# A change to a kernel

A Trainium2 kernel in raw Bass. Each change is traced through the code before it is run; then its result is given, and at the end why.

## The inputs

From the reference program:

~~~python
kernel_name = 'mk_adaln_d1_jaxref_r8_4649f5'
~~~

The reference program's inputs, by name, type and shape:

~~~text
L0_attn_x: float32 [4, 512, 256]
L0_attn_attn_norm_w: float32 [256]
L0_attn_ffn_norm_w: float32 [256]
L0_attn_w_qkv: float32 [768, 256]
L0_attn_w_o: float32 [256, 256]
L0_attn_w_up: float32 [1024, 256]
L0_attn_w_down: float32 [256, 512]
L0_ffn_Wg: float32 [704, 256]
L0_ffn_Wu: float32 [704, 256]
L0_ffn_Wd: float32 [256, 704]
L0_ffn_Wr: float32 [8, 256]
L0_ffn_Ag: float32 [8, 16, 256]
L0_ffn_Bg: float32 [8, 704, 16]
L0_ffn_Au: float32 [8, 16, 256]
L0_ffn_Bu: float32 [8, 704, 16]
L0_ffn_Ad: float32 [8, 16, 704]
L0_ffn_Bd: float32 [8, 256, 16]
L0_c: float32 [4, 256]
L0_wmod: float32 [256, 1536]
~~~

## The kernel

This version passes the check below. Parts that the changes do not touch are left out, as marked.

~~~python
from contextlib import ExitStack
import numpy as np
import concourse.bass as bass
from concourse import mybir
ALU = mybir.AluOpType
ACT = mybir.ActivationFunctionType
F32 = mybir.dt.float32
F32R = mybir.dt.float32r
BF16 = mybir.dt.bfloat16
AX_X = mybir.AxisListType.X
P = 128
B, S, D = 4, 512, 256
KT = D // P
HEADS, HD = 32, 8
BLOCK = S // 4
INTER = 512
# ... lines 17 to 23 left out
GH = 4
HALF = HEADS // 2
GQ = HALF // GH
BLOCKS = S // BLOCK
UNITS = 2 * BLOCKS
AHEAD = 2
PARTS = 3
MROW = PARTS * 32
KS = MROW + GH
# ... lines 33 to 35 left out
TAIL = DFF - FULL
# ... lines 37 to 43 left out
    places, at = {}, 0
# ... lines 45 to 57 left out
    for kt in range(KT):
# ... lines 59 to 72 left out
    pieces, at = [], 0
    for _, src, run in KEPT_RUNS:
# ... lines 75 to 92 left out
    def __init__(self, sem, per_row, before=0):
        self.sem, self.per_row, self.before = sem, per_row, before
    def count(self, row, k, ahead=0):
        return row * self.per_row + (self.before + k + ahead * self.per_row)
# ... lines 97 to 102 left out
def adaln_kernel(nc, x, smalls, wmod, wsplit, wplain, consts, masks, out):
    with ExitStack() as ctx:
        def sb(name, shape, dt=F32):
            return ctx.enter_context(nc.sbuf_tensor(name, shape, dt))
        def signal(name, per_row, before=0):
            return Signal(ctx.enter_context(nc.semaphore(name)), per_row, before)
        w_hi = sb("w_hi", [P, TAIL + SPLIT_COLS], F32R)
        w_lo = sb("w_lo", [P, TAIL + SPLIT_COLS], F32R)
        w_plain = sb("w_plain", [P, PLAIN_COLS])
        const = sb("const", [P, CONST_COLS])
        mask = sb("mask", [P, 3, P], BF16)
# ... lines 114 to 121 stand in the diff
        n_hi = sb("n_hi", [P, KT, S], F32R)
        n_lo = sb("n_lo", [P, KT, S], F32R)
        q_st = sb("q_st", [P, HEADS // GH, S], F32R)
        with nc.sbuf_tensor("k_f", [P, HEADS // GH, S], F32) as k_f:
# ... lines 126 to 132 left out
        arena = sb("arena", [P, 10, S])
        with nc.sbuf_tensor("tile_f", [P, 16, S], F32) as tile_f:
# ... lines 135 to 146 left out
        bank = ctx.enter_context(nc.psum_tensor("bank", [P, 8, S], F32))
        def hi_lo(name):
            at = KEPT[name]
            width = SPLIT[name][1] if name in SPLIT else KT * P
            return w_hi[:, at:at + width], w_lo[:, at:at + width]
        def plain(name):
            at, width = PLAIN[name]
            return w_plain[:, at:at + width]
        def con(name):
            at, width = CONST[name]
            return const[:, at:at + width]
        xc = arena[:, 0:2, :]
        sq = arena[:, 2:4, :]
        v_sb = arena[:, 4:6, :].rearrange("p a (b f) -> p (a b) f", b=2)
        ctx_n = arena[:, 6:8, :]
# ... lines 162 to 165 left out
        silu_out = [arena[:, 2 + i, :] for i in range(2)]
# ... lines 167 to 171 left out
        x_res = tile_f[:, 12:14, :]
# ... lines 173 to 176 left out
        q_ex = [arena_r[:, 4 * i:4 * i + 4, :].rearrange("p g (h s) -> p g h s", h=GH) for i in range(2)]
# ... lines 178 to 195 left out
        tail_stacked = signal("tail_stacked", 0)
        cond_ready = signal("cond_ready", 0)
# ... lines 198 to 204 stand in the diff
                ("std_ready", 2), ("rstd_ready", 2), ("rstd_spread", 2), ("scaled", KT), ("shifted", 1),
# ... lines 206 to 212 stand in the diff
        qk_copied = signal("qk_copied", 4)
        swapped = signal("swapped", 4)
# ... lines 215 to 218 left out
        rope_lo = signal("rope_lo", 4)
# ... lines 220 to 229 left out
        max_done = signal("max_done", 2 * UNITS)
        max_t = signal("max_t", UNITS)
        max_rows = signal("max_rows", UNITS)
        s2_ready = signal("s2_ready", 2 * UNITS)
        exp_done = signal("exp_done", 2 * UNITS)
# ... lines 235 to 241 stand in the diff
        gate_ready = signal("gate_ready", MT)
        up_silu = signal("up_silu", MT)
# ... lines 244 to 266 left out
        ff_prod = signal("ff_prod", FT * VARIANTS)
        ff_hi = signal("ff_hi", FT * VARIANTS)
# ... lines 269 to 275 stand in the diff
        fills = [("s1", 0), ("s1", 1), ("t", 0), ("s1", 2), ("s1", 3), ("t", 1)]
        slot_of = dict(zip(fills, (0, 1, 0, 1, 0, 1)))
        for u in range(UNITS):
            for a in range(2):
                fills += [("s2", 2 * u + a)] + ([("s1", 2 * (u + AHEAD) + a)] if u + AHEAD < UNITS else [])
# ... lines 281 to 285 left out
        def slot(fill):
            at = (2, 4, 0)[slot_of[fill]]
# ... lines 288 to 293 stand in the diff
            tile, step = P // 4, GH * P // 4 + HD
            flat = v_ex[:].rearrange("p j c -> p (j c)")
            whole = flat[:, 0:(GQ - 1) * step + (GH - 1) * tile + HD]
            return bass.AP(whole.tensor, whole.offset, [whole.ap[0], [step, GQ], [tile, GH], [1, HD]])
# ... lines 298 to 302 left out
        def tile_stacked(engine, row, i, ahead):
            engine.wait_ge(stacked[i].sem, stacked[i].count(row, PARTS * GQ * 16, ahead))
        def half_stacked(engine, row, half, ahead):
            for i in (2 * half, 2 * half + 1):
                if i == 3 and row + ahead == 0:
                    engine.wait_ge(first_stacked.sem, PARTS * GQ * 16)
                else:
                    engine.wait_ge(stacked[i].sem, stacked[i].count(row, PARTS * GQ * 16, ahead))
        def stack_parts(engine, i, parts, done=None):
            half, is_k = i // 2, i % 2
            hi, lo = rope_hl[i]
            dest = k_st if is_k else q_st
            for part in parts:
                src = lo if part == (1 if is_k else 2) else hi
                for gq in range(GQ):
                    engine.dma_start(dest[32 * part:32 * part + 32, half * GQ + gq, :].bitcast(F32),
                                     src[32 * gq:32 * gq + 32, :].bitcast(F32))\
                        .then_inc((done or stacked[i]).sem, 16)
        def stack_tile(engine, row, i, ahead):
# ... lines 322 to 326 left out
            engine.wait_ge(rope_lo.sem, rope_lo.count(row, i + 1, ahead))
# ... lines 328 to 336 left out
        def _(sp):
# ... lines 338 to 369 left out
            def highs_back(i):
                half, is_k = i // 2, i % 2
                dest, stack_of = (k_high, k_st) if is_k else (q_high, q_st)
                for gq in range(GQ):
                    src = stack_of[0:32, half * GQ + gq, :]
# ... lines 375 to 411 left out
        def _(pool):
# ... lines 413 to 424 left out
            def spread_keys(row, u, ahead):
                blk, half = u % BLOCKS, u // BLOCKS
                if u in (0, BLOCKS):
                    tile = high_back[2 * half + 1]
                    pool.wait_ge(tile.sem, tile.count(row, GQ * 16, ahead))
                if u >= 2:
                    pool.wait_ge(s1_ready.sem, s1_ready.count(row, 2 * (u - 1), ahead))
                elif ahead:
                    pool.wait_ge(s1_ready.sem, s1_ready.count(row, 2 * UNITS))
                else:
                    pool.wait_ge(high_back[1].sem, GQ * 16)
# ... lines 436 to 439 left out
            def spread_queries(row, u, ahead):
                blk, half = u % BLOCKS, u // BLOCKS
                if u in (0, BLOCKS):
                    tile = stacked[2 * half]
                    pool.wait_ge(tile.sem, tile.count(row, PARTS * GQ * 16, ahead))
                if u >= 2:
# ... lines 446 to 454 stand in the diff
            def spread_values(row, u, ahead):
                blk, half = u % BLOCKS, u // BLOCKS
# ... lines 457 to 460 left out
                elif ahead:
                    pool.wait_ge(pv_done.sem, pv_done.count(row, 2 * UNITS))
                values = v_sb[:, blk, half * P:(half + 1) * P].rearrange("p (g j d) -> p g j d", g=GQ, d=HD)
                nc.gpsimd.tensor_tensor(value_places(), values,
                                        con("one").unsqueeze(2).unsqueeze(3).broadcast_to([P, GQ, GH, HD]),
                                        ALU.mult).then_inc(v_spread.sem, 1)
# ... lines 467 to 473 left out
            def row_steps(row, last):
# ... lines 475 to 483 left out
                if not last:
# ... lines 485 to 489 left out
                    pool.wait_ge(rope_lo.sem, rope_lo.count(row, 4, 1))
# ... lines 491 to 511 left out
            spread_values(0, 0, 0)
            pool.wait_ge(rope_done.sem, 4)
# ... lines 514 to 519 stand in the diff
        @block.scalar
        def _(act):
            act.wait_ge(small_loaded.sem, 16)
            nc.scalar.activation(act_c[:], small[:, 2 * KT:], ACT.Silu).then_inc(cond_ready.sem, 1)
            nc.scalar.preload_act_table(ACT.Sqrt)
# ... lines 525 to 528 left out
            def high_parts(i):
                half, is_k = i // 2, i % 2
                nc.scalar.copy((k_high if is_k else q_high)[:, half, :], rope_hl[i][0].bitcast(F32))\
                    .then_inc(high_back[i].sem, GQ * 16)
            def squares(norm, n, src):
                for t in range(KT):
                    last = nc.scalar.activation(sq[:, t, :], src[:, t, :], ACT.Square)
                last.then_inc(norm.sq_ready.sem, 1)
            def deviation(norm, row, n, ahead):
# ... lines 538 to 554 stand in the diff
                if i >= 2:
                    act.wait_ge(swapped.sem, swapped.count(row, i - 1, ahead))
# ... lines 557 to 564 left out
            def rms_highs(norm, row, ahead):
                for t in range(KT):
                    act.wait_ge(norm.rms_normed.sem, norm.rms_normed.count(row, t + 1, ahead))
                    nc.scalar.copy(n_hi[:, t, :], xc[:, t, :]).then_inc(norm.n_hi_ready.sem, 1)
            def second_norm_highs(row):
# ... lines 570 to 581 stand in the diff
                copy_qk(row, 0, 1)
                nc.scalar.preload_act_table(ACT.Sqrt)
                act.wait_ge(rest.centred.sem, rest.centred.count(row, 1))
                squares(rest, 1, xc)
# ... lines 586 to 598 left out
            def max_to_rows(row, u, ahead):
                blk, half = u % BLOCKS, u // BLOCKS
                act.wait_ge(max_t.sem, max_t.count(row, u + 1, ahead))
                src = slot(("t", u))[MROW:KS, 0, :].rearrange("p (g s) -> p g s", s=P)
# ... lines 603 to 611 left out
            def row_steps(row, last):
                for u in range(UNITS):
                    for a in range(2):
# ... lines 615 to 624 left out
                        else:
                            nc.scalar.activation(prob[a], scores, ACT.Exp, scale=SCALE).then_inc(exp_done.sem, 1)
                        if row == n == 0:
                            max_to_rows(0, 1, 0)
                    if u == 0:
                        act.wait_ge(out_ready.sem, out_ready.count(row, 0))
                        act.wait_ge(front.shifted.sem, front.shifted.count(row, 1))
                        nc.scalar.copy(h[:], h_next[:]).then_inc(h_moved.sem, 1)
# ... lines 633 to 645 left out
                nc.scalar.preload_act_table(ACT.Sqrt)
                for t in range(KT):
# ... lines 648 to 653 stand in the diff
                act.wait_ge(rest.rstd_spread.sem, rest.rstd_spread.count(row, 1))
                nc.scalar.copy(mlp_rstd, bank[:, rest.where, :]).then_inc(mlp_rstd_ready.sem, 1)
                for m in range(MT):
# ... lines 657 to 659 left out
                    nc.scalar.activation(silu_out[m % 2], gate_scaled[m % 2], ACT.Silu).then_inc(up_silu.sem, 1)
# ... lines 661 to 670 left out
                nc.scalar.activation(l_exp[:], l_exp[:], ACT.Exp).then_inc(l_exp_done.sem, 1)
# ... lines 672 to 696 left out
                act.wait_ge(rest.n_lo_ready.sem, rest.n_lo_ready.count(row, 2 * KT))
# ... lines 698 to 720 left out
                for n in range(4, len(FF_STEPS)):
# ... lines 722 to 724 left out
                    else:
                        gate_silu(n)
# ... lines 727 to 732 stand in the diff
            front_squares(0, 0, 0)
            deviation(front, 0, 0, 0)
# ... lines 735 to 758 left out
            act.wait_ge(rope_lo.sem, 2)
# ... lines 760 to 768 left out
        def _(dve):
            nc.vector.memset(eps_col[:], EPS).then_inc(zeroed.sem, 1)
# ... lines 771 to 777 stand in the diff
                                        AX_X, ALU.add).then_inc(heads_known.sem, 1)
                dve.wait_ge(heads_known.sem, 1)
                nc.vector.tensor_reduce(head_of[:], head_sums[:].rearrange("p g h -> p h g"), AX_X, ALU.add)\
                    .then_inc(heads_known.sem, 1)
            def front_columns():
                dve.wait_ge(mod_ready.sem, 1)
                cols = slice(0, 2 * KT)
                nc.vector.tensor_copy(mod_all[:, cols, :], mod_ps(0)[:, cols, :]).then_inc(mod_steps.sem, 1)
                dve.wait_ge(mod_steps.sem, 1)
                part = mod_all[:, KT:2 * KT, :]
                nc.vector.tensor_scalar(part, part, 1.0, None, ALU.add).then_inc(mod_steps.sem, 1)
                dve.wait_ge(mod_steps.sem, 2)
            def other_columns_copied():
                dve.wait_ge(mod_ready.sem, 2)
                cols = slice(2 * KT, 6 * KT)
                nc.vector.tensor_copy(mod_all[:, cols, :], mod_ps(0)[:, cols, :]).then_inc(mod_steps.sem, 1)
            def other_columns():
                dve.wait_ge(mod_steps.sem, 3)
                part = mod_all[:, 4 * KT:5 * KT, :]
                nc.vector.tensor_scalar(part, part, 1.0, None, ALU.add).then_inc(mod_steps.sem, 1)
                for n, c in enumerate((2, 5)):
                    part = mod_all[:, c * KT:(c + 1) * KT, :]
                    sign = gate_tmp[:, n * KT * B:(n + 1) * KT * B].rearrange("p (t b) -> p t b", b=B)
                    nc.vector.tensor_scalar(sign, part, 0.0, 2.0, ALU.is_ge, ALU.mult).then_inc(mod_steps.sem, 1)
                    dve.wait_ge(mod_steps.sem, 5 + 4 * n)
                    nc.vector.scalar_tensor_tensor(part, part, -1.0, part, ALU.mult, ALU.max).then_inc(mod_steps.sem, 1)
                    dve.wait_ge(mod_steps.sem, 6 + 4 * n)
                    nc.vector.tensor_scalar(part, part, 0.25, None, ALU.max).then_inc(mod_steps.sem, 1)
                    dve.wait_ge(mod_steps.sem, 7 + 4 * n)
                    nc.vector.scalar_tensor_tensor(part, sign, -1.0, part, ALU.add, ALU.mult).then_inc(mod_steps.sem, 1)
# ... lines 808 to 822 left out
            def centre(norm, row, ahead, to, src):
                dve.wait_ge(norm.mean_ready.sem, norm.mean_ready.count(row, 1, ahead))
                for t in range(KT):
                    last = nc.vector.tensor_tensor(to[:, t, :], src[:, t, :], bank[:, norm.where, :], ALU.subtract)
                last.then_inc(norm.centred.sem, 1)
# ... lines 828 to 837 stand in the diff
                    dve.wait_ge(norm.n_hi_ready.sem, norm.n_hi_ready.count(row, n * KT + t + 1, ahead))
                    nc.vector.tensor_tensor(n_lo[:, t, :], xc[:, t, :], n_hi[:, t, :].bitcast(F32), ALU.subtract)\
                        .then_inc(norm.n_lo_ready.sem, 1)
# ... lines 841 to 859 stand in the diff
                n_lows(front, row, 0, ahead)
            def rope_sin(row, i, ahead):
                dve.wait_ge(swapped.sem, swapped.count(row, i + 1, ahead))
                if i >= 2:
                    dve.wait_ge(rope_lo.sem, rope_lo.count(row, i - 1, ahead))
# ... lines 865 to 871 left out
            def rope_low(row, i, ahead):
                dve.wait_ge(rope_hi.sem, rope_hi.count(row, i + 1, ahead))
                nc.vector.tensor_tensor(rope_hl[i][1], roped[:, i % 2, :], rope_hl[i][0].bitcast(F32),
                                        ALU.subtract).then_inc(rope_lo.sem, 1)
            def second_keys():
                dve.wait_ge(high_back[1].sem, GQ * 16)
                dve.wait_ge(k_spread.sem, 1)
                nc.vector.tensor_tensor(k_wide[:, 1], k_high[:, 0, P:2 * P].bitcast(F32)
                                        .unsqueeze(1).broadcast_to([P, GH, P]),
                                        head_of[:].unsqueeze(2).broadcast_to([P, GH, P]), ALU.mult)\
                    .then_inc(k_spread.sem, 1)
            def front_rope(row):
                centre(rest, row, 0, xc, h)
# ... lines 885 to 891 stand in the diff
                rope_low(row, 1, 1)
# ... lines 893 to 896 left out
            def unit_max(row, u, ahead):
                if u:
                    dve.wait_ge(max_t.sem, max_t.count(row, u, ahead))
                for a in range(2):
                    n = 2 * u + a
                    dve.wait_ge(s1_ready.sem, s1_ready.count(row, n + 1, ahead))
                    nc.vector.tensor_reduce(neg_max[:, 2 * a:2 * a + 2, MROW:KS],
                                            slot(("s1", n)).rearrange("p a (h s) -> p a h s", s=P),
# ... lines 905 to 912 stand in the diff
                    dve.wait_ge(pv_done.sem, pv_done.count(row, 2 * u + 2))
                    if u == 0:
                        dve.wait_ge(stored.sem, stored.count(row, 0))
                    else:
                        dve.wait_ge(ctx_done.sem, ctx_done.count(row, u))
# ... lines 918 to 921 left out
                    last.then_inc(ctx_done.sem, 1)
                for u in range(UNITS):
                    if not is_last and u == 5:
                        variance(0, row)
                    if u + AHEAD < UNITS:
                        unit_max(row, u + AHEAD, 0)
                    if row == 0 and u == 2:
                        chunk_low(LATE_CHUNK)
# ... lines 930 to 953 stand in the diff
                    dve.wait_ge(up_ready.sem, up_ready.count(row, m + 1))
                    if m >= 2:
                        dve.wait_ge(up_silu.sem, up_silu.count(row, m - 1))
                    nc.vector.tensor_tensor(gate_scaled[m % 2], mlp_rstd, bank[:, up_bank(m, 0), :], ALU.mult)\
# ... lines 958 to 967 left out
                if not is_last:
# ... lines 969 to 989 stand in the diff
                    front_rope(row)
# ... lines 991 to 1052 left out
                def ff_product(n):
# ... lines 1054 to 1060 left out
                    up = bank[:, 3 + 2 * (m % 2), :] if width == P else bank[TAIL:P, 2 + 2 * (m % 2), :]
# ... lines 1062 to 1088 left out
                if not is_last:
                    unit_max(row, 0, 1)
                for k in range(2):
# ... lines 1092 to 1111 stand in the diff
            other_columns_copied()
            other_columns()
# ... lines 1114 to 1128 left out
            rope_sin(0, 3, 0)
            unit_max(0, 0, 0)
# ... lines 1131 to 1138 stand in the diff
        @block.tensor
        def _(pe):
            def normed(w, width, cols, to, high_ready=None, low_ready=None):
                wh, wl = w
# ... lines 1143 to 1152 left out
            def mean(norm, row, ahead):
                pe.wait_ge(x_loaded.sem, x_loaded.count(row, 16, ahead))
                if ahead:
                    pe.wait_ge(out_ready.sem, out_ready.count(row, 0))
# ... lines 1157 to 1159 left out
                last.then_inc(norm.mean_ready.sem, 1)
# ... lines 1161 to 1166 left out
            def mean_squares(norm, row, n, ahead):
                pe.wait_ge(norm.sq_ready.sem, norm.sq_ready.count(row, n + 1, ahead))
                for kt in range(KT):
                    for j in range(S // P):
                        for c in range(0, P, 32):
                            last = nc.tensor.matmul(bank[c:c + 32, norm.where, j:j + 1],
                                                    sq[:, kt, j * P + c:j * P + c + 32], con("mean")[:, 0:1],
                                                    start=kt == j == 0, stop=kt == KT - 1, skip_group_check=True)
                last.then_inc(norm.square_mean.sem, 1)
            def spread_rstd(norm, row, n, ahead):
# ... lines 1177 to 1181 left out
                last.then_inc(norm.rstd_spread.sem, 1)
# ... lines 1183 to 1188 left out
            def project_qk(row, i, ahead, high_ready=None, low_ready=None):
                first = (i // 2) * P + (i % 2) * D
                if i >= 2:
                    pe.wait_ge(qk_copied.sem, qk_copied.count(row, i - 1, ahead))
                normed(hi_lo("qk"), 2 * D, slice(first, first + P), bank[:, 3 + i % 2, :], high_ready,
                       low_ready)\
                    .then_inc(qk_proj.sem, 1)
            def project_v(i):
                wv = hi_lo("v")
                for blk in (2 * i, 2 * i + 1):
                    to = bank[:, 7 if i == 0 else 1, (blk % 2) * D:(blk % 2 + 1) * D]
                    for kt in range(KT):
                        rows = slice(kt * S + blk * P, kt * S + (blk + 1) * P)
                        feats = slice(kt * D, (kt + 1) * D)
                        nh = n_hi[:].rearrange("p t s -> p (t s)")[:, rows]
                        nl = n_lo[:].rearrange("p t s -> p (t s)")[:, rows]
                        nc.tensor.matmul(to, nl, wv[0][:, feats], start=kt == 0, stop=False)
                        nc.tensor.matmul(to, nh, wv[1][:, feats], start=False, stop=False)
                        last = nc.tensor.matmul(to, nh, wv[0][:, feats], start=False, stop=kt == KT - 1)
                last.then_inc(v_proj.sem, 1)
            def front_projections(row):
                def high_ready(kt):
                    pe.wait_ge(front.n_hi_ready.sem, front.n_hi_ready.count(row, kt + 1, 1))
                def low_ready(kt):
                    pe.wait_ge(front.n_lo_ready.sem, front.n_lo_ready.count(row, kt + 1, 1))
                second_mean(row, 0)
                project_qk(row, 0, 1, high_ready, low_ready)
# ... lines 1216 to 1225 stand in the diff
                swap(row, 2, 1)
            def fill(row, kind, n, ahead):
# ... lines 1228 to 1245 left out
            def scores_for_max(row, n, ahead):
                u, a = n // 2, n % 2
                blk, half = u % BLOCKS, u // BLOCKS
                if a == 0:
                    pe.wait_ge(k_spread.sem, k_spread.count(row, u + 1, ahead))
                    if u in (0, BLOCKS):
                        tile = high_back[2 * half]
                        pe.wait_ge(tile.sem, tile.count(row, GQ * 16, ahead))
# ... lines 1254 to 1271 left out
            def row_steps(row, is_last):
                def shifted_scores(n):
                    u, a = n // 2, n % 2
                    blk, half = u % BLOCKS, u // BLOCKS
# ... lines 1276 to 1289 left out
                def contexts(n):
                    u, a = n // 2, n % 2
                    if a == 0:
# ... lines 1293 to 1295 left out
                        else:
                            pe.wait_ge(out_ready.sem, out_ready.count(row, 0))
                    halves = u + AHEAD >= UNITS and a == 0
                    if halves:
                        pe.wait_ge(exp_half.sem, exp_half.count(row, u + AHEAD - UNITS + 1))
                    else:
                        pe.wait_ge(exp_done.sem, exp_done.count(row, n + 1))
                    for j in range(2):
                        if halves and j:
                            pe.wait_ge(exp_done.sem, exp_done.count(row, n + 1))
                        for kind in range(2):
                            for hh in range(GH):
# ... lines 1308 to 1310 left out
                                last = nc.tensor.matmul(tile, weights, prob[a][:, at:at + P],
                                                        start=a == j == kind == 0, stop=a == j == 1,
                                                        skip_group_check=True)
# ... lines 1314 to 1317 left out
                for u in range(UNITS):
# ... lines 1319 to 1327 left out
                    if not is_last:
                        if u == 2:
                            mean(front, row, 1)
                        elif u == 4:
# ... lines 1332 to 1363 stand in the diff
                    if m == 0:
                        mean_squares(rest, row, 0, 0)
                if not is_last:
                    spread_rstd(front, row, 1, 1)
                pe.wait_ge(hidden_done.sem, hidden_done.count(row, 3))
                pe.wait_ge(x1_ready.sem, x1_ready.count(row, KT))
# ... lines 1370 to 1383 left out
                def ffn_high(kt):
                    pe.wait_ge(rest.n_hi_ready.sem, rest.n_hi_ready.count(row, KT + kt + 1))
                def ffn_low(kt):
                    pe.wait_ge(rest.n_lo_ready.sem, rest.n_lo_ready.count(row, KT + kt + 1))
# ... lines 1388 to 1434 left out
                def lora(m, v):
# ... lines 1436 to 1440 left out
                    for i, (name, where) in enumerate(zip(("bg", "bu"), gate_banks[m % 2])):
                        wh, wl = hi_lo(name)
# ... lines 1443 to 1445 left out
                        if i and m == FT - 1:
                            wh, wl = w_hi[:, 0:2 * TAIL], w_lo[:, 0:2 * TAIL]
# ... lines 1448 to 1452 left out
                def down(m, v):
# ... lines 1454 to 1457 left out
                    if v == 0:
                        wh, wl = hi_lo("wd")
                        places = [(bank[:, 6 + t, :], slice(m * D + t * P, m * D + (t + 1) * P)) for t in range(KT)]
                    else:
                        wh, wl = hi_lo("ad")
# ... lines 1463 to 1507 left out
                if not is_last:
                    pe.wait_ge(ff_prod.sem, ff_prod.count(row, len(FF_STEPS)))
                    scores_for_max(row, 1, 1)
                down(FT - 1, 1)
# ... lines 1512 to 1521 stand in the diff
                    for kt in range(KT):
                        for r in range(0, P, 32):
                            at = kt * 6 * D + c * P + r
# ... lines 1525 to 1540 left out
            def high_ready(kt):
                pe.wait_ge(front.n_hi_ready.sem, kt + 1)
            def low_ready(kt):
                pe.wait_ge(front.n_lo_ready.sem, kt + 1)
# ... lines 1545 to 1580 left out
def _constants():
# ... lines 1582 to 1589 left out
    head = np.zeros((P, GH))
    for part in range(PARTS):
# ... lines 1592 to 1595 left out
    before = np.tile((np.arange(E)[None, :] < np.arange(E)[:, None]).reshape(1, -1), (P, 1))
# ... lines 1597 to 1600 left out
def kernel(**inputs):
# ... lines 1602 to 1613 left out
    plain = {"o": _tiles(a["attn_w_o"]), "down": _tiles(a["attn_w_down"]),
             "bd": a["ffn_Bd"].transpose(0, 2, 1).reshape(E * R, D), "r": _tiles(a["ffn_Wr"])}
# ... lines 1616 to 1636 left out
~~~

## The check

Each version is built for the chip and then run in the instruction-level simulator with its race detector on. The run must end, and the outputs must be finite and agree with the reference within bounds. A version can fail by a data race, a semaphore race, a deadlock, NaN or inf, wrong values, a read of memory that it has not written, or a refusal by the build. The simulator fills memory that was never written with NaN and refuses most reads of bytes that still belong to an earlier tile.

## Change 1, to the kernel above

~~~diff
--- before.py
+++ after.py
@@ -114,8 +114,7 @@
         small = sb("small", [P, 2 * KT + KT * B])
         act_c = sb("act_c", [P, KT * B])
         mod_all = sb("mod_all", [P, 6 * KT, B])
-        mod = sb("mod", [P, 6 * KT])
-        front_mod = sb("front_mod", [P, 2 * KT])
+        begun = sb("begun", [P, 1])
         gate_tmp = sb("gate_tmp", [P, 2 * KT * B])
         h_next = sb("h_next", [P, KT, S])
         h = sb("h", [P, KT, S])
@@ -198,7 +197,6 @@
         mod_ready = signal("mod_ready", 0)
         mod_steps = signal("mod_steps", 0)
         zeroed = signal("zeroed", 0)
-        mod_row = signal("mod_row", 1)
         front, rest = [Norm(
             [signal(f"{name}_{what}", per_row) for what, per_row in (
                 ("mean_ready", 1), ("centred", 1), ("sq_ready", 2), ("square_mean", 2),
@@ -206,7 +204,6 @@
                 ("rms_normed", KT), ("n_hi_ready", inputs * KT), ("n_lo_ready", inputs * KT))],
             sb(f"{name}_std", [P, S // P]), sb(f"{name}_rstd", [P, S // P]), where)
             for name, inputs, where in (("front", 1, 7), ("rest", 2, 2))]
-        front_mod_ready = signal("front_mod_ready", 1)
         h_moved = signal("h_moved", 1)
         res_loaded = signal("res_loaded", 16)
         qk_proj = signal("qk_proj", 4)
@@ -235,7 +232,7 @@
         den_done = signal("den_done", UNITS)
         pv_done = signal("pv_done", 2 * UNITS)
         ctx_done = signal("ctx_done", UNITS)
-        o_proj = signal("o_proj", KT)
+        o_proj = signal("o_proj", 2 * KT)
         x1_ready = signal("x1_ready", KT)
         up_ready = signal("up_ready", MT)
         mlp_rstd_ready = signal("mlp_rstd_ready", 1)
@@ -269,7 +266,7 @@
         ff_lo = signal("ff_lo", FT * VARIANTS)
         ff_used = signal("ff_used", FT * VARIANTS - 2)
         z_ready = signal("z_ready", 2)
-        z_steps = signal("z_steps", 3)
+        z_steps = signal("z_steps", 2)
         y_ready = signal("y_ready", 1)
         out_ready = signal("out_ready", 1, before=1)
         stored = signal("stored", 16, before=16)
@@ -288,6 +285,10 @@
             return bank[:, at:at + 2, :]
         def up_bank(m, part):
             return (3, 5, 0, 3)[m] + part
+        def columns(row, c):
+            return mod_all[:, c * KT:(c + 1) * KT, row:row + 1].rearrange("p c b -> p (c b)")
+        def out_bank(half, t):
+            return bank[:, ((0, 1), (2, 5))[half][t], 0:S // 2]
         def mod_ps(where):
             return bank[:, where, 0:6 * KT * B].rearrange("p (c b) -> p c b", b=B)
         def value_places():
@@ -446,9 +447,7 @@
                     pool.wait_ge(s2_ready.sem, s2_ready.count(row, 2 * (u - 1)))
                 pool.wait_ge(max_rows.sem, max_rows.count(row, u + 1, ahead))
                 src = q_st[0:KS, half * GQ:(half + 1) * GQ, blk * P:(blk + 1) * P].bitcast(F32)
-                nc.gpsimd.tensor_tensor(q_ex[u % 2][0:KS, :, 0, :], src,
-                                        con("head")[0:KS, 0:1].unsqueeze(2).broadcast_to([KS, GQ, P]), ALU.mult)
-                for hh in range(1, GH):
+                for hh in range(GH):
                     last = nc.gpsimd.tensor_scalar(q_ex[u % 2][0:KS, :, hh, :], src,
                                                    con("head")[0:KS, hh:hh + 1], 1.0, ALU.mult, ALU.mult)
                 last.then_inc(q_spread.sem, 1)
@@ -514,6 +513,7 @@
             spread_queries(0, 0, 0)
             pool.wait_ge(k_spread.sem, 2)
             spread_keys(0, 2, 0)
+            pool.wait_ge(rope_lo.sem, 4)
             unit_begun(0, 1, 0)
             for row in range(B):
                 row_steps(row, row == B - 1)
@@ -538,17 +538,17 @@
                 act.wait_ge(norm.square_mean.sem, norm.square_mean.count(row, n + 1, ahead))
                 nc.scalar.activation(norm.std[:], bank[:, norm.where, 0:S // P], ACT.Sqrt, bias=eps_col[:])\
                     .then_inc(norm.std_ready.sem, 1)
-            def shift(norm, row, ahead, to, src, columns):
+            def shift(norm, row, ahead, to, src, shifts):
                 for t in range(KT):
                     act.wait_ge(norm.scaled.sem, norm.scaled.count(row, t + 1, ahead))
-                    last = nc.scalar.activation(to[:, t, :], src[:, t, :], ACT.Identity, bias=columns[:, t:t + 1])
+                    last = nc.scalar.activation(to[:, t, :], src[:, t, :], ACT.Identity, bias=shifts[:, t:t + 1])
                 last.then_inc(norm.shifted.sem, 1)
                 act.wait_ge(norm.shifted.sem, norm.shifted.count(row, 1, ahead))
             def front_squares(row, n, ahead):
                 if n == 0:
                     act.wait_ge(front.centred.sem, front.centred.count(row, 1, ahead))
                 else:
-                    shift(front, row, ahead, h_next, h_next, front_mod[:, 0:KT])
+                    shift(front, row, ahead, h_next, h_next, columns(row + ahead, 0))
                 squares(front, n, h_next)
             def copy_qk(row, i, ahead):
                 act.wait_ge(qk_proj.sem, qk_proj.count(row, i + 1, ahead))
@@ -570,12 +570,12 @@
                 for t in range(KT):
                     act.wait_ge(rest.scaled.sem, rest.scaled.count(row, t + 1))
                     nc.scalar.activation(n_hi[:, t, :], xc[:, t, :], ACT.Identity,
-                                         bias=mod[:, 3 * KT + t:3 * KT + t + 1]).then_inc(rest.n_hi_ready.sem, 1)
+                                         bias=columns(row, 3)[:, t:t + 1]).then_inc(rest.n_hi_ready.sem, 1)
             def second_norm_shift(row):
                 for t in range(KT):
                     act.wait_ge(rest.n_lo_ready.sem, rest.n_lo_ready.count(row, KT + t + 1))
                     last = nc.scalar.activation(xc[:, t, :], xc[:, t, :], ACT.Identity,
-                                                bias=mod[:, 3 * KT + t:3 * KT + t + 1])
+                                                bias=columns(row, 3)[:, t:t + 1])
                 last.then_inc(rest.shifted.sem, 1)
             def front_projections(row):
                 rms_highs(front, row, 1)
@@ -648,6 +648,8 @@
                     act.wait_ge(x1_ready.sem, x1_ready.count(row, t + 1))
                     nc.scalar.activation(n_hi[:, t, :], h[:, t, :], ACT.Identity, scale=small[:, KT + t:KT + t + 1])\
                         .then_inc(rest.n_hi_ready.sem, 1)
+                if not last:
+                    act.wait_ge(front.square_mean.sem, front.square_mean.count(row, 2, 1))
                 squares(rest, 0, h)
                 deviation(rest, row, 0, 0)
                 nc.scalar.preload_act_table(ACT.Silu)
@@ -727,6 +729,7 @@
                         product_high(n - 1)
                 product_high(len(FF_STEPS) - 1)
                 if not last:
+                    nc.scalar.preload_act_table(ACT.Exp)
                     for u in range(AHEAD):
                         max_to_rows(row, u, 1)
             act.wait_ge(zeroed.sem, 1)
@@ -771,7 +774,7 @@
             for w in (w_hi, w_lo):
                 nc.vector.memset(w[:, 0:TAIL].bitcast(F32), 0.0).then_inc(tail_stacked.sem, 1)
             nc.vector.memset(l_max[:], 0.0).then_inc(stored.sem, 16)
-            nc.vector.memset(mod[:], 0.0).then_inc(out_ready.sem, 1)
+            nc.vector.memset(begun[:], 0.0).then_inc(out_ready.sem, 1)
             def head_columns():
                 dve.wait_ge(const_loaded.sem, 16)
                 nc.vector.tensor_reduce(head_sums[:], con("ident").rearrange("p (g h d) -> p g h d", h=GH, d=HD),
@@ -828,10 +831,10 @@
             def inverse(norm, row, n, ahead):
                 dve.wait_ge(norm.std_ready.sem, norm.std_ready.count(row, n + 1, ahead))
                 nc.vector.reciprocal(norm.rstd[:], norm.std[:]).then_inc(norm.rstd_ready.sem, 1)
-            def scale(norm, row, n, ahead, to, src, columns, done):
+            def scale(norm, row, n, ahead, to, src, factors, done):
                 dve.wait_ge(norm.rstd_spread.sem, norm.rstd_spread.count(row, n + 1, ahead))
                 for t in range(KT):
-                    nc.vector.scalar_tensor_tensor(to[:, t, :], src[:, t, :], columns[:, t:t + 1],
+                    nc.vector.scalar_tensor_tensor(to[:, t, :], src[:, t, :], factors[:, t:t + 1],
                                                    bank[:, norm.where, :], ALU.mult, ALU.mult).then_inc(done.sem, 1)
             def n_lows(norm, row, n, ahead):
                 for t in range(KT):
@@ -841,19 +844,15 @@
             def second_norm_lows(row):
                 for t in range(KT):
                     dve.wait_ge(rest.n_hi_ready.sem, rest.n_hi_ready.count(row, KT + t + 1))
-                    nc.vector.scalar_tensor_tensor(n_lo[:, t, :], xc[:, t, :], mod[:, 3 * KT + t:3 * KT + t + 1],
+                    nc.vector.scalar_tensor_tensor(n_lo[:, t, :], xc[:, t, :], columns(row, 3)[:, t:t + 1],
                                                    n_hi[:, t, :].bitcast(F32), ALU.add, ALU.subtract)\
                         .then_inc(rest.n_lo_ready.sem, 1)
             def variance(n, row):
                 dve.wait_ge(front.square_mean.sem, front.square_mean.count(row, n + 1, 1))
                 nc.vector.tensor_scalar(front.std[:], bank[:, front.where, 0:S // P], EPS, None, ALU.add)\
                     .then_inc(front.std_ready.sem, 1)
-            def front_modulation(row, ahead):
-                nc.vector.tensor_copy(front_mod[:], mod_all[:, 0:2 * KT, bass.ds(row + ahead, 1)]
-                                      .rearrange("p c b -> p (c b)")).then_inc(front_mod_ready.sem, 1)
             def front_scale(row, ahead):
-                dve.wait_ge(front_mod_ready.sem, front_mod_ready.count(row, 1, ahead))
-                scale(front, row, 0, ahead, h_next, h_next, front_mod[:, KT:2 * KT], front.scaled)
+                scale(front, row, 0, ahead, h_next, h_next, columns(row + ahead, 1), front.scaled)
             def front_rms(row, ahead):
                 dve.wait_ge(front.shifted.sem, front.shifted.count(row, 1, ahead))
                 scale(front, row, 1, ahead, xc, h_next, small[:, 0:KT], front.rms_normed)
@@ -885,7 +884,7 @@
                 rope_sin(row, 0, 1)
                 inverse(rest, row, 1, 0)
                 rope_add(row, 0, 1)
-                scale(rest, row, 1, 0, xc, xc, mod[:, 4 * KT:5 * KT], rest.scaled)
+                scale(rest, row, 1, 0, xc, xc, columns(row, 4), rest.scaled)
                 rope_low(row, 0, 1)
                 rope_sin(row, 1, 1)
                 rope_add(row, 1, 1)
@@ -905,8 +904,6 @@
                                             AX_X, ALU.max, negate=True).then_inc(max_done.sem, 1)
             def row_steps(row, is_last):
                 dve.wait_ge(out_ready.sem, out_ready.count(row, 0))
-                nc.vector.tensor_copy(mod[:], mod_all[:, :, bass.ds(row, 1)].rearrange("p c b -> p (c b)"))\
-                    .then_inc(mod_row.sem, 1)
                 def normalise(u):
                     blk, half = u % BLOCKS, u // BLOCKS
                     acc = bank[:, 6, 0:2 * P]
@@ -930,24 +927,27 @@
                     if not is_last:
                         if u == 0:
                             dve.wait_ge(front.shifted.sem, front.shifted.count(row, 1))
-                            front_modulation(row, 1)
                         elif u == 3:
                             centre(front, row, 1, h_next, h_next)
                         elif u == 6:
                             front_scale(row, 1)
                     normalise(u)
-                if not is_last:
-                    variance(1, row)
                 dve.wait_ge(h_moved.sem, h_moved.count(row, 1))
-                for t in range(KT):
-                    dve.wait_ge(o_proj.sem, o_proj.count(row, t + 1))
-                    nc.vector.tensor_tensor(h[:, t, :], h[:, t, :], bank[:, t, :], ALU.add).then_inc(x1_ready.sem, 1)
+                for half in range(2):
+                    tokens = slice(half * S // 2, (half + 1) * S // 2)
+                    for t in range(KT):
+                        dve.wait_ge(o_proj.sem, o_proj.count(row, half * KT + t + 1))
+                        last = nc.vector.tensor_tensor(h[:, t, tokens], h[:, t, tokens], out_bank(half, t), ALU.add)
+                        if half:
+                            last.then_inc(x1_ready.sem, 1)
                 for t in range(KT):
                     dve.wait_ge(x1_ready.sem, x1_ready.count(row, t + 1))
                     dve.wait_ge(rest.n_hi_ready.sem, rest.n_hi_ready.count(row, t + 1))
                     nc.vector.scalar_tensor_tensor(n_lo[:, t, :], h[:, t, :], small[:, KT + t:KT + t + 1],
                                                    n_hi[:, t, :].bitcast(F32), ALU.mult, ALU.subtract)\
                         .then_inc(rest.n_lo_ready.sem, 1)
+                if not is_last:
+                    variance(1, row)
                 inverse(rest, row, 0, 0)
                 dve.wait_ge(mlp_rstd_ready.sem, mlp_rstd_ready.count(row, 1))
                 def scale_gate(m):
@@ -969,21 +969,20 @@
                     dve.wait_ge(rest.n_lo_ready.sem, rest.n_lo_ready.count(row, KT))
                     front_rms(row, 1)
                 dve.wait_ge(res_loaded.sem, res_loaded.count(row, 16))
-                dve.wait_ge(mod_row.sem, mod_row.count(row, 1))
                 for t in range(KT):
-                    nc.vector.scalar_tensor_tensor(x_res[:, t, :], h[:, t, :], mod[:, 2 * KT + t:2 * KT + t + 1],
+                    nc.vector.scalar_tensor_tensor(x_res[:, t, :], h[:, t, :], columns(row, 2)[:, t:t + 1],
                                                    x_res[:, t, :], ALU.mult, ALU.add).then_inc(residual_ready.sem, 1)
                 for t in range(KT):
                     dve.wait_ge(residual_ready.sem, residual_ready.count(row, t + 1))
                     dve.wait_ge(down_ready.sem, down_ready.count(row, t + 1))
-                    nc.vector.scalar_tensor_tensor(h[:, t, :], bank[:, t, :], mod[:, 2 * KT + t:2 * KT + t + 1],
+                    nc.vector.scalar_tensor_tensor(h[:, t, :], bank[:, t, :], columns(row, 2)[:, t:t + 1],
                                                    mlp_rstd, ALU.mult, ALU.mult).then_inc(down_scaled.sem, 1)
                     dve.wait_ge(down_scaled.sem, down_scaled.count(row, t + 1))
                     nc.vector.tensor_tensor(h[:, t, :], h[:, t, :], x_res[:, t, :], ALU.add).then_inc(x2_ready.sem, 1)
                 if is_last:
                     centre(rest, row, 0, xc, h)
                     inverse(rest, row, 1, 0)
-                    scale(rest, row, 1, 0, xc, xc, mod[:, 4 * KT:5 * KT], rest.scaled)
+                    scale(rest, row, 1, 0, xc, xc, columns(row, 4), rest.scaled)
                     second_norm_lows(row)
                 else:
                     dve.wait_ge(front.n_lo_ready.sem, front.n_lo_ready.count(row, KT, 1))
@@ -1092,20 +1091,17 @@
                     dve.wait_ge(z_ready.sem, z_ready.count(row, k + 1))
                     nc.vector.tensor_tensor(silu_out[k], picks_t[2 + k], bank[:, k, :], ALU.mult)\
                         .then_inc(z_steps.sem, 1)
-                dve.wait_ge(z_steps.sem, z_steps.count(row, 2))
-                nc.vector.tensor_tensor(silu_out[0], silu_out[0], silu_out[1], ALU.add).then_inc(z_steps.sem, 1)
                 if not is_last:
                     unit_max(row, 1, 1)
                 dve.wait_ge(y_ready.sem, y_ready.count(row, 1))
                 for t in range(KT):
                     last = nc.vector.scalar_tensor_tensor(pair_tmp[t], bank[:, 6 + t, :],
-                                                          mod[:, 5 * KT + t:5 * KT + t + 1], h[:, t, :],
+                                                          columns(row, 5)[:, t:t + 1], h[:, t, :],
                                                           ALU.mult, ALU.add)
                 last.then_inc(out_ready.sem, 1)
             head_columns()
             centre(front, 0, 0, h_next, h_next)
             front_columns()
-            front_modulation(0, 0)
             inverse(front, 0, 0, 0)
             front_scale(0, 0)
             chunk_low(0)
@@ -1131,8 +1127,8 @@
             rope_low(0, 2, 0)
             rope_add(0, 3, 0)
             second_keys()
+            unit_max(0, 1, 0)
             rope_low(0, 3, 0)
-            unit_max(0, 1, 0)
             chunk_low(2)
             for row in range(B):
                 row_steps(row, row == B - 1)
@@ -1216,10 +1212,10 @@
                 second_mean(row, 1)
                 project_qk(row, 1, 1)
                 swap(row, 0, 1)
+                project_qk(row, 2, 1)
                 mean_squares(rest, row, 1, 0)
-                project_qk(row, 2, 1)
+                project_v(0)
                 spread_rstd(rest, row, 1, 0)
-                project_v(0)
                 swap(row, 1, 1)
                 project_v(1)
                 project_qk(row, 3, 1)
@@ -1332,32 +1328,48 @@
                             mean_squares(front, row, 0, 1)
                         elif u == 5:
                             spread_rstd(front, row, 0, 1)
-                        elif u == 7:
-                            mean_squares(front, row, 1, 1)
                 pe.wait_ge(plain_loaded.sem, 9 * 16)
                 pe.wait_ge(tail_stacked.sem, 4)
                 for c in range(1, len(CHUNKS)):
                     pe.wait_ge(chunk_lo[c].sem, 1)
-                for kt in range(KT):
-                    pe.wait_ge(ctx_done.sem, ctx_done.count(row, (kt + 1) * BLOCKS))
+                for kt, units, half in ((0, BLOCKS, 0), (0, BLOCKS, 1), (1, BLOCKS + BLOCKS // 2, 0), (1, UNITS, 1)):
+                    pe.wait_ge(ctx_done.sem, ctx_done.count(row, units))
                     for t in range(KT):
-                        last = nc.tensor.matmul(bank[:, t, :], plain("o")[:, kt * D + t * P:kt * D + (t + 1) * P],
-                                                ctx_n[:, kt, :], start=kt == 0, stop=kt == KT - 1)
+                        last = nc.tensor.matmul(out_bank(half, t), plain("o")[:, kt * D + t * P:kt * D + (t + 1) * P],
+                                                ctx_n[:, kt, half * S // 2:(half + 1) * S // 2], start=kt == 0,
+                                                stop=kt == KT - 1)
                         if kt == KT - 1:
                             last.then_inc(o_proj.sem, 1)
-                def mlp_high(kt):
-                    pe.wait_ge(rest.n_hi_ready.sem, rest.n_hi_ready.count(row, kt + 1))
-                def mlp_low(kt):
-                    pe.wait_ge(rest.n_lo_ready.sem, rest.n_lo_ready.count(row, kt + 1))
+                if not is_last:
+                    mean_squares(front, row, 1, 1)
+                def first_up():
+                    wh, wl = hi_lo("up")
+                    at = [[slice(kt * 2 * INTER + part * INTER, kt * 2 * INTER + part * INTER + P) for part in range(2)]
+                          for kt in range(KT)]
+                    to = [bank[:, up_bank(0, part), :] for part in range(2)]
+                    for kt in range(KT):
+                        pe.wait_ge(rest.n_hi_ready.sem, rest.n_hi_ready.count(row, kt + 1))
+                        for part in range(2):
+                            nc.tensor.matmul(to[part], wl[:, at[kt][part]], n_hi[:, kt, :], start=kt == 0, stop=False,
+                                             skip_group_check=True)
+                            nc.tensor.matmul(to[part], wh[:, at[kt][part]], n_hi[:, kt, :], start=False, stop=False,
+                                             skip_group_check=True)
+                    for kt in range(KT):
+                        pe.wait_ge(rest.n_lo_ready.sem, rest.n_lo_ready.count(row, kt + 1))
+                        for part in range(2):
+                            last = nc.tensor.matmul(to[part], wh[:, at[kt][part]], n_lo[:, kt, :], start=False,
+                                                    stop=kt == KT - 1, skip_group_check=True)
+                    return last
                 for m in range(MT):
                     if m == 2:
                         pe.wait_ge(x1_ready.sem, x1_ready.count(row, KT))
                     if m == 3:
                         pe.wait_ge(hidden_done.sem, hidden_done.count(row, 1))
-                    for part in range(2):
+                    if m == 0:
+                        last = first_up()
+                    for part in range(2) if m else ():
                         last = normed(hi_lo("up"), 2 * INTER, slice(part * INTER + m * P, part * INTER + (m + 1) * P),
-                                      bank[:, up_bank(m, part), :],
-                                      *((mlp_high, mlp_low) if m == part == 0 else ()))
+                                      bank[:, up_bank(m, part), :])
                         if m == 1 and part == 0:
                             spread_rstd(rest, row, 0, 0)
                     last.then_inc(up_ready.sem, 1)
@@ -1512,10 +1524,11 @@
                 down(FT - 1, 2)
                 if not is_last:
                     second_scores_for_max(row, 1)
-                pe.wait_ge(z_steps.sem, z_steps.count(row, 3))
-                for t in range(KT):
-                    last = nc.tensor.matmul(bank[:, 6 + t, :], plain("bd")[:, t * P:(t + 1) * P], silu_out[0],
-                                            start=False, stop=True, skip_group_check=True)
+                for k in range(2):
+                    pe.wait_ge(z_steps.sem, z_steps.count(row, k + 1))
+                    for t in range(KT):
+                        last = nc.tensor.matmul(bank[:, 6 + t, :], plain("bd")[:, t * P:(t + 1) * P], silu_out[k],
+                                                start=False, stop=k == 1, skip_group_check=True)
                 last.then_inc(y_ready.sem, 1)
             def modulate(columns, where):
                 for c in columns:
~~~

### Trace

1. Hunks in order.
- `mod`, `front_mod` go; `begun` [P,1] comes.
- `mod_row` and `front_mod_ready` go; `o_proj` is 2*KT = 4 per row; `z_steps` is 2 per row.
- Helpers `columns` (strided view of `mod_all`) and `out_bank` (banks 0,1 / 2,5, 256 columns) are new.
- Pool: head 0 of `q_ex` uses `tensor_scalar`; a wait on `rope_lo` 4 precedes `unit_begun(0, 1, 0)`.
- ACT: biases come from `columns`; a wait on `front.square_mean` precedes `squares(rest, 0, h)`; an Exp table preload is added.
- DVE: `begun` memset; scalars from `columns`; x1 is added in token halves; `variance(1, row)` moves later; the z sum goes; `unit_max(0, 1, 0)` moves ahead of `rope_low(0, 3, 0)`.
- PE: `project_qk(2)` and `project_v(0)` move; `mean_squares(front, row, 1, 1)` moves behind the o projection, which is halved; `first_up` is new; `bd` runs over both k.

2. Shape of `columns(row, c)`. `mod_all` is [P, 12, 4]; the slice is [P, 2, 1], merged to [P, 2] with step 4; `[:, t:t+1]` is [P, 1]. Offsets are fp32 elements, so alignment holds, and dim 0 remains the partition. Row reaches 3 at most, because `row + ahead` is used only when a next row exists. `modulate(columns, where)` shadows the name only locally, so callers still reach the helper; `scale` and `shift` renamed their parameters.

3. Are the bytes written before each reader? Chunks 0 and 1: `front_columns` ends with a wait on `mod_steps` 2, before `front_scale(0, 0)`; ACT's shift waits `front.scaled`, which follows. The copy of chunks 2 to 5 gives 3, and `other_columns` waits 3. Chunk 4 is final at 4, and the wait on 5 covers it. Chunk 2 is final at 8, and the wait on 9 covers it. Chunk 3 is read by ACT only after `rest.scaled`, or `rest.n_lo_ready`, both from DVE after the copy. Chunk 5 is final at 12; its explicit wait, if any, is left out. Its first reader is the end of row 0, after DVE waits such as `down_scaled`, which DVE itself raises much later; in-order completion covers the write. Nobody rewrites `mod_all` in the rows, so removing the per-row copy leaves no reuse hazard.

4. Removed waits. `mod_row` guarded only the copy into `mod`. `front_mod_ready` guarded only `front_mod`. The `out_ready` wait at row start stays, and `begun` still gives its initial increment, matching `before=1`.

5. o projection by hand. Pass (kt 0, units 4, halves 0 and 1) starts banks 0,1,2,5. Pass (1, 6, half 0) needs tokens 0..255, blocks 0 and 1 of the second half, units 4 and 5: count 6 is right. Pass (1, 8, half 1) needs all. `start` occurs once per bank, so `first_mm` clears no other group. `o_proj` rises 1,2 for half 0 and 3,4 for half 1; DVE waits `half * KT + t + 1` = 1,2,3,4. Counts agree.

6. Are banks 2 and 5 free at that point? They belong to slots (2,3) and (4,5). The last scores there are consumed by exp; `contexts(15)` waits `exp_done` 16, and PE has issued it earlier, since the whole unit loop stands ahead of the projection in PE's own order. Bank 6 holds the accumulator and bank 7 the front norm, so DVE's `normalise` does not share a bank.

7. Who overwrites banks 2 and 5 next? `up_bank(1, 0)` is 5, and PE waits `x1_ready` only at m == 2. Could m == 1 collide with DVE reading bank 5? `first_up` waits `rest.n_hi_ready` 2; ACT raises that after `x1_ready` 2, which only `half == 1`, t == 1 increments: the very read of bank 5. Closed. Bank 2 is written by `mean_squares(rest, row, 0, 0)`, which waits `sq_ready`, raised by ACT after both x1 counts. While DVE reads bank 0, PE may be writing 1, 2, 5 or 7 only.

8. x1 halves. Half 0 carries no increment, but DVE is a strict FIFO and half 1 follows; ACT's read of full `h[:, t, :]` waits `x1_ready` t + 1. Values match.

9. `sq` between norms. Front squares (n = 1) are now read by PE after the o projection, while ACT would overwrite `sq` for the rest norm. The added `act.wait_ge(front.square_mean.sem, front.square_mean.count(row, 2, 1))` closes it. Cycle? PE's `mean_squares` needs `sq_ready` 2, ACT work from earlier in the row (its exact line is left out), and `ctx_done`; neither needs ACT's later squares. DVE's moved `variance` follows the low parts, which need `n_hi_ready`, issued by ACT ahead of the new wait. `inverse(rest, row, 0, 0)` comes after. No cycle in printed lines. Bank 7 was last read by `front_scale`, which `sq_ready` 2 follows.

10. `first_up`. Weights sit at `kt*2*INTER + part*INTER`, width 128, as `normed` receives for m = 0. Banks 3 and 4 each start at kt 0 once and get wl·hi, wh·hi, wh·lo for both kt. `last` is the final matmul; matmuls complete in order, so `up_ready` covers bank 3. With m = 0 the loop is empty; m = 1 keeps its `spread_rstd`.

11. z. DVE products raise `z_steps` 1 and 2 per row; PE waits 1, then 2. The sum z0 + z1 becomes two accumulating matmuls into banks 6 and 7, `start=False`, as before. PE now reads `silu_out[1]` = arena row 3 later. Its next printed writer is `squares` in the next row, after ACT waits `out_ready`, which follows `y_ready`. Closed.

12. Front projections. `project_qk(2)` waits `qk_copied` 1, which ACT gives before its squares, so no loop. `project_v(0)` writes bank 7, whose front reader produced the `n_hi` values already awaited. `spread_rstd` later only delays DVE's scale.

13. Prelude. `unit_max(0, 1, 0)` needs `s1_ready` 4 and `max_t` 1; keys come from `second_keys`, issued before it. `s1` 3 reuses slot 0 after `t` 0, so ACT's `max_to_rows(0, 0, 0)` matters. Could ACT be waiting there for `rope_lo` 4? ACT's printed wait is `rope_lo` 2; the surrounding lines are left out, so this stays the residual risk. Pool's new wait on 4 holds back `unit_begun(0, 1, 0)`; keys for unit 1 do not come from it, so `unit_max` does not need it. It restores the order lost by the swap.

14. Pool head 0: the same `tensor_scalar` as heads 1 to 3, SBUF only, 100 partitions, column 0 of `head`. Exp preload changes no data.

15. Weighing: no printed line fails. The riskiest new access is m = 1 writing bank 5, closed by `pe.wait_ge(rest.n_hi_ready.sem, rest.n_hi_ready.count(row, kt + 1))`. The remaining doubt is a hidden prelude cycle around `rope_lo` 4. The forecast is a pass.

Verdict before the run: it passes the check (chance of passing: 80 in 100).

### Result

The version passed the check. It also gave the right result on a Trainium2 chip.

## Why change 1 passed

A near version failed with a data race:

~~~text
RaceCondition: Single-core race (core 0)
WRITE(arena) without proper synchronization with prior op READ(arena) which is PE instruction #685, but this WRITE is only synchronized with PE instructions through #684.
Prior Instruction I-4200 :  PE Matmult wait:S[front_sq_ready]>=4 out=[dt.float32@bank_set+3584:[[4096, 32], [1, 1]]] in=[dt.float32@const_set+1152:[[1477, 128], [1, 1]], dt.float32@arena_set+1024:[[5120, 128], [1, 32]]] start_tensor_calc=True stop_tensor_calc=False tile_size=(128, 32) tile_position=(0, 0) 
[cut]
~~~

From that version to this one:

~~~diff
--- before.py
+++ after.py
@@ -649,4 +649,6 @@
                     nc.scalar.activation(n_hi[:, t, :], h[:, t, :], ACT.Identity, scale=small[:, KT + t:KT + t + 1])\
                         .then_inc(rest.n_hi_ready.sem, 1)
+                if not last:
+                    act.wait_ge(front.square_mean.sem, front.square_mean.count(row, 2, 1))
                 squares(rest, 0, h)
                 deviation(rest, row, 0, 0)
~~~

The weak point is `sq`, rows 2 and 3 of `arena`. ACT fills it for the front norm, PE reads it in `mean_squares(front, row, 1, 1)`, and ACT refills it in `squares(rest, 0, h)`.

In the kernel before the change PE ran those reads at `u == 7`, before the output projection. The chain `o_proj` → DVE → `x1_ready` → ACT therefore covered them, since matmuls complete in program order. The change moves the reads behind the projection, and that chain then ends before them.

The added `act.wait_ge(front.square_mean.sem, front.square_mean.count(row, 2, 1))` closes the gap: `last.then_inc(norm.square_mean.sem, 1)` sits on the final matmul of the reads. At row 0 the wait is for 4.

The near version lacks only that wait. Its message names a PE read with `front_sq_ready` at 4, from `arena_set+1024` (row 2, 2 × 512) into `bank_set+3584` (bank 7): row 0's moved call, first matmul. The write is synchronized only through #684, the PE instruction before that call. The writer is not named, but the wait that removes the race stands directly before `squares(rest, 0, h)`, which writes `sq`.

No cycle follows: the moved reads wait for `front.sq_ready` and come after the `ctx_done` waits, and the run with the added wait did not deadlock. DVE's moved `variance(1, row)` comes after low parts whose `n_hi_ready` ACT gives before the wait. The rule is in the message; the matmul order is the Trainium skill's TensorE page.

The trace in hindsight. The forecast was right. Step 9 decided it: it found the new reuse of `sq` and quoted the closing wait, exactly what the near version lacks. Step 15 ranked bank 5 as riskiest; step 7's closure of it holds, yet the near version's fault was at `sq`.

Two numbers are counts within a row, not the semaphore's values. Step 9's `sq_ready` 2 is a wait for 4 at row 0, where the call has n = 1 and ahead = 1, as the message prints. Step 12's `qk_copied` 1 is a wait for 5 at row 0 with ahead = 1.

Step 13 rested on left-out lines around `rope_lo`, and "restores the order lost by the swap" was a guess. The run settles that the prelude does not deadlock in the simulator or on the chip; it does not show why the Pool wait was added.

To carry over. When a read of a reused buffer is moved behind the instruction whose semaphore used to cover it, check that the buffer's next writer waits, directly or through other engines, on a count raised by the moved read itself or, for a read by a compute instruction, by a later compute instruction or an explicit drain of the same engine, and that this wait closes no cycle.
